# A change to a kernel

A Trainium2 kernel in raw Bass. Each change is traced through the code before it is run; then its result is given, and at the end why.

## The inputs

The reference program's inputs, by name, type and shape:

~~~text
x: float32 [512, 768]
src: int32 [8704]
dst: int32 [8704]
edge_type_3: int32 [8704]
edge_type_4: int32 [8704]
L0_gnn_W1: float32 [768, 6144]
L0_gnn_a_src1: float32 [8, 768]
L0_gnn_a_dst1: float32 [8, 768]
L0_gnn_b1: float32 [6144]
L0_gnn_W2: float32 [6144, 768]
L0_gnn_a_src2: float32 [1, 768]
L0_gnn_a_dst2: float32 [1, 768]
L0_gnn_b2: float32 [768]
L1_gnn_W1: float32 [3, 768, 768]
L1_gnn_q1: float32 [768, 4]
L1_gnn_k1: float32 [768, 4]
L1_gnn_b1: float32 [768]
L1_gnn_W2: float32 [3, 768, 768]
L1_gnn_q2: float32 [768, 1]
L1_gnn_k2: float32 [768, 1]
L1_gnn_b2: float32 [768]
L2_gnn_W1: float32 [4, 768, 768]
L2_gnn_root1: float32 [768, 768]
L2_gnn_b1: float32 [768]
L2_gnn_W2: float32 [4, 768, 768]
L2_gnn_root2: float32 [768, 768]
L2_gnn_b2: float32 [768]
L2_gnn_W3: float32 [4, 768, 768]
L2_gnn_root3: float32 [768, 768]
L2_gnn_b3: float32 [768]
L3_gnn_W1: float32 [768, 768]
L3_gnn_b1: float32 [768]
L3_gnn_W2: float32 [768, 768]
L3_gnn_b2: float32 [768]
~~~

## The kernel

This version passes the check below. Parts that the changes do not touch are left out, as marked.

~~~python
from contextlib import ExitStack
import concourse.bass as bass
import numpy as np
from concourse import mybir
F32 = mybir.dt.float32
F32R = mybir.dt.float32r
BF16 = mybir.dt.bfloat16
F16 = mybir.dt.float16
I16 = mybir.dt.int16
I32 = mybir.dt.int32
ALU = mybir.AluOpType
ACT = mybir.ActivationFunctionType
P = 128
N = 512
D = 768
E = 8704
NB = N // P
KB = D // P
# ... lines 19 to 23 left out
CH = E // P
NEG = -1.0e30
EPS_SOFTMAX = 1e-16
EPS_NORM = 1e-5
SLOPE = 0.2
GROUPS = [(0, 24), (24, 48), (48, CH)]
PACK = 2.0 ** -12
SHIFT = -0.375
ROUND = 1.5 * 2.0 ** 23
HIDDEN_ROWS = (2, 3, 5)
PAIRS = [(1, 0, 1, 0, 1), (1, 2, 3, 2, 3), (0, 0, 1, 4, 5)]
SLOT3 = 4
TOTAL = 7
BIG = 4096.0
def early_loads(nc, ctx):
# ... lines 39 to 49 stand in the diff
    hv = early[:, NB * D + 6 * HW:NB * D + 8 * HW].rearrange("p (a f) -> p a f", a=2)
    return acc, w_raw, hv
WT_PIECES = 2 * 3
WT_GROUPS = 3 * WT_PIECES // 2
EARLY_R = 1
EARLY_TILES = 4
HEAD_R = 1
LAST_R = 2
def piece_at(i):
    return i // 6, i % 6 // 2, i % 2
def count_edges(nc, shared, x, weights, edges, counts, masks, flag):
    shared["edges"] = edges
def count_and_weigh(nc, shared, x, weights, attn1, bias_rows, counts, masks, flag):
    edges, wkq, hidden_bias = shared["edges"], shared["wkq"], shared["hidden_bias"]
    with ExitStack() as ctx:
        def sb(name, shape, dt):
            return ctx.enter_context(nc.sbuf_tensor(name, shape, dt))
        def sem(name):
            return ctx.enter_context(nc.semaphore(name))
# ... lines 69 to 75 left out
        src_hot = sb("src_hot", [P, CH, N], BF16)
        early, raw_in, res_in = shared["early"]
        dst_hot = early[:].bitcast(BF16).rearrange("p (c n) -> p c n", n=N)
# ... lines 79 to 84 left out
        rel_c = sb("rel_c", [P, NB, N], F32)
        out16 = sb("out16", [P, 4, NB, N], I16)
        most = sb("most", [P, 1], F32)
        most_row = sb("most_row", [1, 1], F32)
        flag_i = sb("flag_i", [1, 1], I32)
        ident_f = shared["ident"]
        ident_b = sb("ident_b", [P, P], BF16)
        kq_cols = shared["kq_cols"]
# ... lines 93 to 99 left out
        mask = src_hot[:, 4 * NB:8 * NB]
        ps = ctx.enter_context(nc.psum_tensor("count_ps", [P, 2, NB, N], F32))
        def turned_tile(t, m):
            return ps[:, 1, m].bitcast(BF16)[:, 0:N]
        edges_in = sem("edges_in")
        setup = sem("setup")
        iota_done = sem("iota_done")
        ident_done = sem("ident_done")
        hot_ready = sem("hot_ready")
        hot_used = sem("hot_used")
        tile_read = sem("tile_read")
        rounded = sem("rounded")
        summed = sem("summed")
        unpacked = sem("unpacked")
        scaled = sem("scaled")
# ... lines 115 to 121 stand in the diff
        last_a = sem("last_a")
        c_part = sem("c_part")
        c_ready = sem("c_ready")
        has_ready = sem("has_ready")
        turned = sem("turned")
        mask_act = sem("mask_act")
        mask_dve = sem("mask_dve")
        most_ready = sem("most_ready")
        most_turned = sem("most_turned")
        flag_ready = sem("flag_ready")
        kq_in = sem("kq_in")
        hidden_in = sem("hidden_in")
        wt_in = [sem(f"wt_in{i}") for i in range(EARLY_R * WT_PIECES)]
        wt_turned = sem("wt_turned")
        wt_copied = sem("wt_copied")
        wk_done = sem("wk_done")
        wk_copied = sem("wk_copied")
        wk_turned = sem("wk_turned")
# ... lines 140 to 147 left out
        block = ctx.enter_context(nc.Block())
        @block.sync
        def _(sp):
            sp.dma_start(edge_i[:], edges).then_inc(edges_in, 16)
            for k in range(KB):
                sp.dma_start(kq_cols[:, k, :], attn1[:, :, k * P:(k + 1) * P].rearrange("s h p -> p (s h)"),
                             allow_slow_non_contiguous=True).then_inc(kq_in, 16)
            for i in range(2):
                load_piece(sp, i)
            for i, row in enumerate(HIDDEN_ROWS):
                sp.dma_start(hidden_bias[:, i, :], bias_rows[row:row + 1].rearrange("o (k p) -> p (o k)", k=KB),
                             allow_slow_non_contiguous=True).then_inc(hidden_in, 16)
            order = [(PAIRS[0][4], 1), (PAIRS[0][3], 0), (PAIRS[1][4], 1), (PAIRS[1][3], 0), (TOTAL, 3),
                     (PAIRS[2][4], 1), (PAIRS[2][3], 0), (SLOT3 + 2, 2)]
            for done, (slot, half) in enumerate(order):
                if done == 5:
                    acc, w_raw, _ = split_early(early)
                    sp.wait_ge(hot_used, spans[last][1])
                    for i in range(2, EARLY_R * WT_PIECES):
                        load_piece(sp, i)
# ... lines 168 to 184 stand in the diff
            nc.gpsimd.memset(ident_f[:], 0.0).then_inc(summed, 1)
            pool.wait_ge(summed, 1)
            nc.gpsimd.affine_select(out=ident_f[:], in_=ident_f[:], compare_op=ALU.not_equal, fill=1.0, base=0,
                                    pattern=[[-1, P]], channel_multiplier=1).then_inc(ident_done, 1)
            steps = 1
            for group in range(last):
                pair, g = divmod(group, per_pair)
                slot = group % 2
                pool.wait_ge(rounded, group + 1)
                if g == 0:
                    if pair == 2:
                        pool.wait_ge(total_done, 1)
                    nc.gpsimd.tensor_tensor(sum_a[:, pair % 2], packed[:, slot], sum_b[:, pair % 2],
                                            ALU.subtract).then_inc(unpacked, 1)
                else:
                    nc.gpsimd.tensor_tensor(packed[:, slot], packed[:, slot], whole[:, slot], ALU.subtract).then_inc(summed, 1)
                    pool.wait_ge(unpacked, group)
                    nc.gpsimd.tensor_tensor(sum_b[:, pair % 2], sum_b[:, pair % 2], whole[:, slot], ALU.add).then_inc(summed, 1)
                    steps += 2
                    pool.wait_ge(summed, steps)
                    nc.gpsimd.tensor_tensor(sum_a[:, pair % 2], sum_a[:, pair % 2], packed[:, slot],
# ... lines 206 to 217 left out
        def _(act):
            def copy(dst, src, bias=0.0, scale=1.0):
                return nc.scalar.activation(dst, src, ACT.Copy, bias=bias, scale=scale)
            to_count = dict(scale=1.0 / PACK, bias=-SHIFT * per_pair / PACK)
            for group, (_, end) in enumerate(spans):
# ... lines 223 to 228 left out
                if pair >= 0 and group % per_pair == 0:
                    act.wait_ge(unpacked, group)
                    copy(sum_a[:, pair], sum_a[:, pair], **to_count).then_inc(scaled, 1)
                    if pair:
                        act.wait_ge(pairs_stored, 32)
                    copy(out16[:, 1], sum_b[:, pair]).then_inc(out16_ready, 1)
                    act.wait_ge(scaled, pair + 1)
                    copy(out16[:, 0], sum_a[:, pair]).then_inc(out16_ready, 1)
                if group == last - 1:
                    act.wait_ge(total_done, 2)
                    copy(out16[:, 3], total[:]).then_inc(out16_ready, 1)
# ... lines 240 to 247 left out
            for m in range(NB):
                act.wait_ge(turned, m + 1)
                copy(mask[:, m], turned_tile(0, m), scale=-NEG, bias=NEG).then_inc(mask_act, 1)
            copy_weights(0, 4)
            act.wait_ge(pairs_stored, 64)
            for m in range(NB):
                act.wait_ge(last_a, m + 1)
                copy(sum_a[:, 0, m], sum_a[:, 0, m], **to_count).then_inc(scaled, 1)
            copy_weights(4, 6)
            act.wait_ge(last_b, NB)
            copy(out16[:, 1], sum_b[:, 0]).then_inc(out16_ready, 1)
            copy_weights(6, 8)
            act.wait_ge(scaled, 2 + NB)
            copy(out16[:, 0], sum_a[:, 0]).then_inc(out16_ready, 1)
            copy_weights(8, 9)
            copy_attention_weights(0)
# ... lines 264 to 273 stand in the diff
            def step(ins):
                n[0] += 1
                ins.then_inc(setup, 1)
                dve.wait_ge(setup, n[0])
            dve.wait_ge(ident_done, 1)
            nc.vector.tensor_copy(ident_b[:], ident_f[:]).then_inc(ident_done, 1)
            dve.wait_ge(iota_done, 1)
            step(nc.vector.tensor_copy(node_f[:], node_i[:]))
            dve.wait_ge(edges_in, 16)
            step(nc.vector.tensor_copy(edge_f[:], edge_i[:]))
            for pair, (kinds, type_a, type_b, _, _) in enumerate(PAIRS):
                kind = edge_f[:, 2 + kinds, :]
                step(nc.vector.tensor_scalar(first[:], kind, float(type_a), PACK, ALU.is_equal, ALU.mult))
                step(nc.vector.scalar_tensor_tensor(weight[:, pair, :], kind, float(type_b), first[:],
                                                    ALU.is_equal, ALU.add))
            def one_hot(pair, c, slot):
                if pair == 0:
                    nc.vector.tensor_scalar(src_hot[:, bass.ds(c, 1)], node_f[:], edge_f[:, 0, bass.ds(c, 1)], None, ALU.is_equal)
                nc.vector.tensor_scalar(dst_hot[:, bass.ds(slot, 1)], node_f[:], edge_f[:, 1, bass.ds(c, 1)],
                                        weight[:, pair, bass.ds(c, 1)], ALU.is_equal, ALU.mult).then_inc(hot_ready, 1)
            def round_group(group):
                pair, g = divmod(group, per_pair)
                dve.wait_ge(tile_read, NB * (group + 1))
                if g == 0 and pair == 2:
                    dve.wait_ge(total_done, 1)
                    dve.wait_ge(out16_ready, 2)
                nc.vector.tensor_scalar(sum_b[:, pair % 2] if g == 0 else whole[:, group % 2], packed[:, group % 2],
                                        ROUND, -ROUND, ALU.add, ALU.add).then_inc(rounded, 1)
            for group, (begin, end) in enumerate(spans):
                pair = group // per_pair
                lo = begin - CH * pair
                with dve.Fori(0, (end - begin) // 2) as i:
                    for half in range(2):
                        if group:
                            dve.wait_ge(hot_used, i * 2 + (spans[group - 1][0] + half + 1))
                        one_hot(pair, i * 2 + (lo + half), i * 2 + half)
# ... lines 310 to 316 left out
            slot = last % 2
            for m in range(NB):
                dve.wait_ge(tile_read, NB * last + m + 1)
                nc.vector.tensor_scalar(whole[:, slot, m], packed[:, slot, m], ROUND, -ROUND, ALU.add, ALU.add).then_inc(last_whole, 1)
            dve.wait_ge(unpacked, last)
            for m in range(NB):
                dve.wait_ge(last_whole, m + 1)
                nc.vector.tensor_tensor(packed[:, slot, m], packed[:, slot, m], whole[:, slot, m], ALU.subtract).then_inc(last_part, 1)
            for m in range(NB):
                dve.wait_ge(last_part, m + 1)
                nc.vector.tensor_tensor(sum_a[:, 0, m], sum_a[:, 0, m], packed[:, slot, m], ALU.add).then_inc(last_a, 1)
            for m in range(NB):
                nc.vector.tensor_tensor(sum_b[:, 0, m], sum_b[:, 0, m], whole[:, slot, m], ALU.add).then_inc(last_b, 1)
            for m in range(NB):
                dve.wait_ge(last_b, m + 1)
                nc.vector.tensor_tensor(rel_c[:, m], total[:, m], sum_b[:, 0, m], ALU.subtract).then_inc(c_part, 1)
            dve.wait_ge(most_turned, 1)
            step(nc.vector.tensor_reduce(most_row[:], ps[0:1, 1, 0, 0:P], mybir.AxisListType.X, ALU.max))
            nc.vector.tensor_scalar(flag_i[:], most_row[:], BIG, None, ALU.is_ge).then_inc(flag_ready, 1)
# ... lines 336 to 340 left out
            for m in range(NB):
                dve.wait_ge(c_part, m + 1)
                nc.vector.tensor_tensor(rel_c[:, m], rel_c[:, m], sum_a[:, 0, m], ALU.subtract).then_inc(c_ready, 1)
            for m in range(NB):
                dve.wait_ge(c_ready, m + 1)
                nc.vector.tensor_scalar(has_edge[:, 3 * NB + m], rel_c[:, m], 1.0, None, ALU.min).then_inc(has_ready, 1)
            for t, row in ((2, 1), (3, 3)):
                for m in range(NB):
                    dve.wait_ge(turned, NB * t + m + 1)
                    nc.vector.tensor_scalar(mask[:, NB * row + m], turned_tile(t, m), 1.0, -NEG,
                                            ALU.subtract, ALU.mult).then_inc(mask_dve, 1)
            dve.wait_ge(wkq_hi, 1)
            nc.vector.tensor_tensor(wkq[:, :, 1, 0:8 * EARLY_R], ps[:, 0, 0, 0:8 * EARLY_R * KB].rearrange("p (k v) -> p k v", k=KB),
                                    wkq[:, :, 0, 0:8 * EARLY_R].bitcast(F32), ALU.subtract).then_inc(wkq_lo, 1)
            dve.wait_ge(wkq_lo, 1)
        @block.tensor
        def _(pe):
            for group, (begin, end) in enumerate(spans):
# ... lines 359 to 374 left out
            def turn_mask(t):
                for m in range(NB):
                    if t == 0:
                        pe.wait_ge(tile_read, NB * last)
                    elif t < 3:
                        pe.wait_ge(mask_act, NB * (t - 1) + m + 1)
                    else:
                        pe.wait_ge(mask_dve, m + 1)
# ... lines 383 to 399 left out
            def weigh_weights(g):
                pe.wait_ge(wt_copied, g + 1)
                for unit in range(2 * g, 2 * g + 2):
# ... lines 403 to 408 left out
                    mm = nc.tensor.matmul(ps[0:8, 0, 2 + t // 2, column:column + 2 * P], kq_cols[:, 3 * n + ft, :],
# ... lines 410 to 416 left out
            for g in range(EARLY_R * WT_GROUPS + 1):
# ... lines 418 to 421 left out
                if g == 2:
                    pe.wait_ge(most_ready, 1)
                    pe.wait_ge(mask_act, 1)
                    nc.tensor.transpose(ps[0:1, 1, 0, 0:P], most[:], ident_f[:]).then_inc(most_turned, 1)
            pe.wait_ge(flag_ready, 1)
# ... lines 427 to 433 left out
            mm.then_inc(wk_turned, 1)
# ... lines 435 to 451 left out
                items.append((h - 1, None, s // 9))
    return items + [(HEADS1 - 1, None, 0), (HEADS1 - 1, None, 1)]
def graph_layers(nc, shared, x, weights, attn0, attn1, attn2, bias_cols, bias_rows, counts, masks, flag, kept, out):
    PASSES = 2 * WEIGHT_BLOCKS
    count_and_weigh(nc, shared, x, weights, attn1, bias_rows, counts, masks, flag)
    wkq, hidden_bias = shared["wkq"], shared["hidden_bias"]
    with ExitStack() as ctx:
        def sb(name, shape, dt):
            return ctx.enter_context(nc.sbuf_tensor(name, shape, dt))
        def sem(name):
            return ctx.enter_context(nc.semaphore(name))
        with nc.sbuf_tensor("last_raw", [P, WT_PIECES, 2, HW], F32) as last_raw:
            pass
        cols_x = sb("cols_x", [P, 2, KB, N], F32R)
        wide = [sb(f"wide{i}", [P, 2, KB * N], F32R) for i in range(3)]
# ... lines 467 to 472 stand in the diff
        xt = sb("xt", [P, 2, N], F32)
        yt = sb("yt", [P, 2, N], F32)
        v_bc = sb("v_bc", [P, N], F32)
        r_den = sb("r_den", [P, N], F32)
        alpha = sb("alpha", [P, N], F32R)
        ident = shared["ident"]
        ones = sb("ones", [P, P], F32R)
        sel = sb("sel", [P, 3 * 8], F32R)
        pick = sb("pick", [4, 2], F32R)
        b_cols = sb("b_cols", [P, HEADS0 * KB + KB], F32)
        al_part = sb("al_part", [P, 8, NB], F32)
        al = sb("al", [P, 2, 2, NB], F32)
        al1 = sb("al1", [P, 2, REL3, HEADS1, NB], F32)
        kc = sb("kc", [P, HEADS1, NB, 2], F32)
        ks = sb("ks", [P, 2, 2, NB], F32)
# ... lines 488 to 499 left out
        waited = sb("waited", [P, 1], F32)
        flag_sb = sb("flag_sb", [1, 1], I32)
# ... lines 502 to 506 left out
        vec = multi[:, 1024:1024 + 2 * D].rearrange("p (a f) -> p a f", a=2)
        vec4 = multi[:].rearrange("p (a f) -> p a f", a=NB)
        resid = multi[:].rearrange("p (m f) -> p m f", m=NB)
# ... lines 510 to 518 left out
        cnt16 = mask[:].bitcast(I16)
        kq_cols = shared["kq_cols"]
# ... lines 521 to 530 left out
        ps = ctx.enter_context(nc.psum_tensor("ps", [P, 8, N], F32))
# ... lines 532 to 574 left out
        wk_turned = sem("late_cols")
        wkq_ready = sem("wkq_ready")
# ... lines 577 to 580 left out
        turn_hi = sem("turn_hi")
        turn_lo = sem("turn_lo")
# ... lines 583 to 603 left out
        vec_in = sem("vec_in")
        cnt_in = sem("cnt_in")
        mask_in = sem("mask_in")
        b_in = sem("b_in")
        small_in = sem("small_in")
        kept_out = sem("kept_out")
        block = ctx.enter_context(nc.Block())
        @block.sync
        def _(sp):
            def load_pass(j):
                for p in range(3):
                    sp.wait_ge(w_low, j * 3 + (p - 2))
                    sp.dma_start(w_raw[:, p], weights[bass.ds(j, 1), p]).then_inc(raw_in[p], 16)
            def load_piece(i):
                _, t, n = piece_at(i)
                if i >= 4:
# ... lines 620 to 627 stand in the diff
                load_pass(j)
            sp.wait_ge(turn_done, KB)
            for i in range(4):
                load_piece(i)
            load_pass(4)
            load_pass(5)
            for i in range(4, WT_PIECES):
                load_piece(i)
            with sp.Fori(6, 30) as j:
                load_pass(j)
            sp.wait_ge(prod_done, 4 * 26)
            for i in range(WT_PIECES):
                _, t, n = piece_at(i)
                sp.dma_start(last_raw[:, i], weights[32 + 2 * LAST_R + n, t]).then_inc(last_in, 16)
            with sp.Fori(30, PASSES) as j:
# ... lines 643 to 648 stand in the diff
                pool.wait_ge(sel_done, i + 1)
                nc.gpsimd.affine_select(out=sel_f, in_=sel_f, compare_op=ALU.not_equal, fill=1.0, base=-first,
                                        pattern=[[-1, 24]], channel_multiplier=1).then_inc(sel_done, 1)
            def low_of(dst, whole, high):
                return nc.gpsimd.tensor_tensor(dst, whole, high.bitcast(F32), ALU.subtract)
            def weights_low(slot, count):
                for p in range(3):
                    pool.wait_ge(w_high, count + (p + 1))
                    low_of(w_pair[:, slot, 1, 2 * p:2 * p + 2, :], w_raw[:, p],
                           w_pair[:, slot, 0, 2 * p:2 * p + 2, :]).then_inc(w_low, 1)
            def relation_low(first_tile, first_pass):
                for r in range(REL3):
                    for u in range(8):
                        n, m = u // 4, u % 4
                        part = slice(n * HW, (n + 1) * HW)
# ... lines 664 to 667 left out
            with pool.Fori(0, 17) as i:
                for slot in range(2):
                    weights_low(slot, i * 6 + 3 * slot)
            relation_low(64, 34)
            items = relational_items()
            for i, (h, s, c) in enumerate(items):
# ... lines 674 to 694 left out
            with pool.Fori(23, PASSES // 2) as i:
                for slot in range(2):
                    weights_low(slot, i * 6 + 3 * slot)
        @block.tensor
        def _(pe):
            def product(j, m, left, free, value, turned=None):
                if free is not None:
                    pe.wait_ge(free, value)
# ... lines 703 to 712 left out
            def turn_small(table, width):
                for m in range(NB):
                    mm = nc.tensor.transpose(ps[0:width, 6, m * P:(m + 1) * P], table[:, m, :], ident[:])
                mm.then_inc(misc_done, 1)
            def turn_source():
                for m in range(NB):
                    mm = nc.tensor.transpose(ps[0:2, 6, m * P:(m + 1) * P], kc[:, 0, m, :], ident[:])
                mm.then_inc(misc_done, 1)
            def spread_source():
                nc.tensor.matmul(ps[:, 7, :], ones[0:2, :], q_rows[0:2, :], start=True, stop=True).then_inc(misc_done, 1)
            def spread_uv():
                nc.tensor.matmul(ps[:, 7, :], pick[:, 0:1].to_broadcast([4, P]), q_rows, start=True, stop=True)
                nc.tensor.matmul(ps[:, 6, :], pick[:, 1:2].to_broadcast([4, P]), q_rows, start=True, stop=True).then_inc(misc_done, 1)
            def turn(count, ready=None):
                for f in range(KB):
                    if f >= 4:
                        pe.wait_ge(turn_lo, count + f - 3)
                    for m in range(NB):
                        if f == 0 and ready is not None:
                            pe.wait_ge(acc_ready, ready + m + 1)
                        mm = nc.tensor.transpose(ps[:, 4 + f % 4, m * P:(m + 1) * P], acc[:, m, f * P:(f + 1) * P], ident[:])
# ... lines 734 to 741 stand in the diff
                for unit in range(2 * g, 2 * g + 2):
                    i, ft = unit // 3, unit % 3
                    if ft == 0 and base == 0:
                        pe.wait_ge(wt_in[i % 4], 16 * (i // 4 + 1))
                    raw = last_raw[:, i] if base else wt_raw[:, i % 4]
                    for a in range(2):
                        column = (unit % 2) * 2 * P + a * P
                        mm = nc.tensor.transpose(ps[:, 4 + g % 2, column:column + P], raw[:, a, ft * P:(ft + 1) * P], ident[:])
                mm.then_inc(wt_turned, 1)
            def weigh_weights(g, base=0):
                pe.wait_ge(wt_copied, base + g + 1)
                for unit in range(2 * g, 2 * g + 2):
                    i, ft = unit // 3, unit % 3
                    _, t, n = piece_at(i)
                    column = (t % 2) * 2 * P
                    end = n == 1 and ft == 2
                    mm = nc.tensor.matmul(ps[0:8, t // 2, column:column + 2 * P], kq_cols[:, 3 * n + ft, :],
# ... lines 759 to 769 left out
            def turn_late_weights():
# ... lines 771 to 776 left out
                mm.then_inc(wk_turned, 1)
# ... lines 778 to 892 left out
            def turn_last_weights():
                pe.wait_ge(wk_hi, 2)
                for k in range(KB):
                    mm = nc.tensor.transpose(ps[:, 4, 8 * k:8 * (k + 1)], hv_rows[0:8, k * P:(k + 1) * P], ident[0:8, 0:8])
                mm.then_inc(wk_turned, 1)
# ... lines 898 to 927 left out
            turn(KB, ready=0)
# ... lines 929 to 935 left out
            def attention_rows():
                pe.wait_ge(wkq_ready, 4)
                for k in range(KB):
                    nc.tensor.matmul(ps[0:48, 6, :], wkq[:, k, :, :].rearrange("p a v -> p (a v)"), cols_x[:, 0, k, :],
                                     start=(k == 0), stop=(k == KB - 1), skip_group_check=True)
                    mm = nc.tensor.matmul(ps[0:24, 6, :], wkq[:, k, 0, :], cols_x[:, 1, k, :],
# ... lines 942 to 955 left out
            def turn_all_uv():
                pe.wait_ge(uv_ready, 10)
                for m in range(NB):
                    mm = nc.tensor.transpose(ps[0:48, 6, m * P:(m + 1) * P], uvc[:, 48 * m:48 * (m + 1)], ident[:])
# ... lines 960 to 1073 left out
                turn_small(uvc_of[2], 4)
            def spread_last_uv():
                pe.wait_ge(q_ready, 36)
                spread_uv()
            pe.wait_ge(rows_low, 32)
            pe.wait_ge(rows_ready, 88)
            row_sums(rows[0], prob_sets[0], 140, tile_copied, 109, 8, {2: last_source, 3: spread_last_source})
            pe.wait_ge(den_read, 2)
            pe.wait_ge(rows_low, 40)
            row_sums(rows[1], prob_sets[1], 144, row_read, 13, 16, {1: turn_last_uv, 2: spread_last_uv})
            pe.wait_ge(den_read, 3)
            pe.wait_ge(rows_low, 48)
            row_sums(rows[2], prob_sets[0], 148, row_read, 21, 24)
            def turn_back(ready, count):
                pe.wait_ge(ready, count + 1)
# ... lines 1089 to 1094 stand in the diff
                    t = number * KB + f
                    if t >= 2:
                        pe.wait_ge(y_done, t - 1)
                    if number < REL4 and f == 1:
                        pe.wait_ge(deg_read, number + 1)
                    if back is not None:
                        if f == 1:
                            turn_back(scaled, back - first_back + KB - 1)
                        pe.wait_ge(back_lo, back + f + 1)
                    bank = ps[:, 4 + f % 2, :]
                    nc.tensor.matmul(bank, rows[0][:, 0, 0, f * P:(f + 1) * P], prob[:, 0, 0, :], start=True, stop=False)
                    with pe.If(many > 0):
                        for s in range(NB):
                            for a in range(2):
                                nc.tensor.matmul(bank, rows[0][:, a, s, f * P:(f + 1) * P], prob[:, 1, s, :], start=False, stop=False)
# ... lines 1110 to 1189 left out
        def _(act):
            def copy(dst, src):
                return nc.scalar.activation(dst, src, ACT.Copy)
            def split_high(j, slot, wait=True):
                for p in range(3):
                    act.wait_ge(raw_in[p], j * 16 + 16)
                    if p == 0 and wait:
                        act.wait_ge(prod_done, j * 4 - 4)
                    copy(w_pair[:, slot, 0, 2 * p:2 * p + 2, :], w_raw[:, p]).then_inc(w_high, 1)
# ... lines 1199 to 1219 left out
            def exponential(w, slot, bias):
                act.wait_ge(x_pre, w + 1)
                nc.scalar.activation(xt[:, slot], xt[:, slot], ACT.Exp, bias=bias).then_inc(x_exp, 1)
            def elu_exponential(w, slot, y, bias, part=slice(0, P)):
                act.wait_ge(x_pre, w + 1)
                nc.scalar.activation(xt[part, slot], xt[part, slot], ACT.Exp)
# ... lines 1226 to 1240 left out
            def head(h, parity, j_rows, j_out, with_next, with_last):
                if with_next:
# ... lines 1243 to 1260 left out
                    act.dma_start(vec, attn0[bass.ds(h + 2, 1)].partition_broadcast(P)).then_inc(vec_in, 16)
# ... lines 1262 to 1276 left out
                else:
# ... lines 1278 to 1280 left out
                    act.wait_ge(wk_turned, 1)
                    late = ps[:, 3, 0:16 * KB].rearrange("p (k a v) -> p k a v", k=KB, a=2)
                    for a in range(2):
                        copy(wkq[:, :, a, 8 * HEAD_R:8 * (HEAD_R + 1)], late[:, :, a, :]).then_inc(wkq_ready, 1)
# ... lines 1285 to 1294 left out
            act.dma_start(vec, attn0[1:2].partition_broadcast(P)).then_inc(vec_in, 16)
# ... lines 1296 to 1304 left out
                copy(rows[0][:, 0, m, :], acc[:, m, :]).then_inc(rows_top, 1)
            copy_weights(0, 2, WT_GROUPS)
            copy_rows(41, 2)
            copy_weights(2, 7, WT_GROUPS)
            copy_rows(43, 4)
            copy_weights(7, 8, WT_GROUPS)
            copy_v(44)
            for s in range(NB + 1):
                if s < NB:
                    exponential(80 + s, s % 2, ks[:, 0, 1, s:s + 1])
                if s == 0:
                    copy_weights(8, 9, WT_GROUPS)
                if s >= 1:
                    high(80 + s - 1, y_tiles[(s - 1) % 2], prob[:, 0, s - 1, :])
# ... lines 1319 to 1327 stand in the diff
            def keep(layer):
# ... lines 1329 to 1336 stand in the diff
            act.dma_start(mask[:], masks[1]).then_inc(mask_in, 16)
            keep(0)
            turn(KB)
            act.wait_ge(kept_out, 16)
            act.dma_start(acc_flat[:, 2048:].bitcast(BF16).rearrange("p (m n) -> p m n", m=NB), masks[2]).then_inc(mask2_in, 16)
            items = relational_items()
            def exp_item(i):
                if i < len(items):
                    h, s, c = items[i]
                    if c is None:
                        exponential(W_AT + i, i % 2, ks1[:, 1, s // 4, h, s % 4:s % 4 + 1])
                    else:
                        f, part = PIECES[2 * h + c]
                        elu_exponential(W_AT + i, i % 2, y_ring1[i % 3], b_cols[part, HEADS0 * KB + f:HEADS0 * KB + f + 1], part)
            def high_item(i):
# ... lines 1352 to 1365 left out
            for r in range(REL3):
                for u in range(8):
                    n, m = u // 4, u % 4
                    t = 8 * r + u
                    if t == 7:
                        act.wait_ge(max_done, 13)
                        act.dma_start(mask[:], masks[3]).then_inc(mask_in, 16)
                        for i in range(REL3):
                            act.dma_start(count16[i], counts[SLOT3 + i]).then_inc(cnt_in, 16)
# ... lines 1375 to 1399 left out
            act.dma_start(acc[:, 0:2], attn2.partition_broadcast(P)).then_inc(vec_in, 16)
            act.dma_start(mask[:], masks[1]).then_inc(mask_in, 16)
            for r in range(REL3):
                for u in range(8):
# ... lines 1404 to 1409 left out
                    if r and u == 7:
                        act.wait_ge(max_done, 21 + r)
                        act.dma_start(mask[:], masks[1 + r]).then_inc(mask_in, 16)
# ... lines 1413 to 1433 left out
            act.dma_start(b_row, bias_rows[1:2].partition_broadcast(P)).then_inc(b_in, 16)
            act.dma_start(resid, kept).then_inc(res_in, 16)
            act.dma_start(cnt16, counts[0]).then_inc(cnt_in, 16)
            def count_high(number):
                act.wait_ge(cnt_in, 16 * (4 + number))
# ... lines 1439 to 1443 left out
            def load_count(number, matrix):
                act.wait_ge(cnt_lo, number)
                act.dma_start(cnt16, matrix).then_inc(cnt_in, 16)
# ... lines 1447 to 1452 left out
            load_count(1, counts[1])
# ... lines 1454 to 1462 left out
            def finish_columns(i, j, next_weights, keep_columns):
                for f in range(KB + 1):
                    if f < KB:
                        act.wait_ge(prod_done, 4 * j + (f + 1 + (f + 1) // 3))
                        bias = hidden_bias[:, i, f:f + 1]
# ... lines 1468 to 1475 left out
            for layer in range(3):
                j = 44 + 10 * layer
                if layer == 2:
                    act.wait_ge(b_used, 2)
                    act.dma_start(b_row, bias_rows[4:5].partition_broadcast(P)).then_inc(b_in, 16)
                for r in range(REL4):
# ... lines 1482 to 1484 left out
                    if r + 1 < REL4:
                        count_high(4 * layer + r + 2)
                        load_count(4 * layer + r + 2, counts[TOTAL if layer == 2 and r == 2 else (r + 2) % REL4])
                    elif layer == 2:
                        act.wait_ge(y_lo, KB * 12)
                        act.wait_ge(kept_out, 32)
                        act.dma_start(resid, kept).then_inc(res_in, 16)
                        act.wait_ge(diag_added, 1)
                        count_high(13)
                    else:
                        count_high(4 * layer + 5)
                        load_count(4 * layer + 5, counts[1])
# ... lines 1497 to 1513 left out
            act.dma_start(b_row, bias_rows[6:7].partition_broadcast(P)).then_inc(b_in, 16)
            edge_high(12, cols_y[0])
            act.wait_ge(kept_out, 48)
            act.dma_start(resid, kept).then_inc(res_in, 16)
# ... lines 1518 to 1525 left out
        def _(dve):
# ... lines 1527 to 1538 left out
            def copy(dst, src):
                return nc.vector.tensor_copy(dst, src)
# ... lines 1541 to 1549 left out
            def split_tile(q, m, n, dst, dots, dotted=None):
# ... lines 1551 to 1559 left out
                for v, (vector, total) in enumerate(dots):
# ... lines 1561 to 1575 left out
            def maxima(misc, total, done, tiles=None, bank=7, spread=misc_done, mask=mask):
# ... lines 1577 to 1580 left out
                for m in range(NB):
                    ins = nc.vector.tensor_tensor_reduce(out=(xt, yt)[m // 2][:, m % 2], in0=ps[:, bank, :], in1=mask[:, m, :], scale=1.0,
                                                         scalar=-3.0e38, op0=ALU.add, op1=ALU.max, accum_out=total[:, m:m + 1])
                ins.then_inc(max_done, 1)
                dve.wait_ge(max_done, done)
# ... lines 1586 to 1601 left out
            def exponent(w, slot, source, u, v, first=False):
                if not first:
                    dve.wait_ge(x_mid, w - 1)
                nc.vector.scalar_tensor_tensor(xt[:, slot], u, source, v, ALU.add, ALU.max).then_inc(x_pre, 1)
            def weigh(w, slot, y, count, before=None):
# ... lines 1607 to 1609 left out
                nc.vector.scalar_tensor_tensor(y, xt[:, slot], 1.0, count, ALU.min, ALU.mult).then_inc(x_mid, 1)
# ... lines 1611 to 1613 left out
            def elu_start(read, slot, y, bank, bias, before, part=slice(0, P)):
# ... lines 1615 to 1617 left out
                nc.vector.tensor_scalar(xt[part, slot], y[part], bias, 0.0, ALU.add, ALU.min).then_inc(x_pre, 1)
            def elu_end(w, slot, y, part=slice(0, P)):
                dve.wait_ge(x_exp, w + 1)
                nc.vector.scalar_tensor_tensor(y[part], xt[part, slot], -1.0, y[part],
                                               ALU.add, ALU.max).then_inc(x_mid, 1)
            def denominators(bank):
                mark(nc.vector.tensor_scalar(r_den[:], bank, EPS_SOFTMAX, None, ALU.add))
                wait_steps()
                nc.vector.reciprocal(r_den[:], r_den[:]).then_inc(rd_done, 1)
            turn(0)
            dve.wait_ge(consts, 1)
            nc.vector.memset(pick_f, 0.0).then_inc(consts, 1)
            dve.wait_ge(consts, 2)
            mark(nc.vector.memset(pick_f[0:2, 0:1], 1.0))
            wait_steps()
            mark(nc.vector.tensor_scalar(pick_f[:, 1:2], pick_f[:, 0:1], -1.0, 1.0, ALU.mult, ALU.add))
            wait_steps()
            mark(copy(ones[:], ones_f))
            dve.wait_ge(sel_done, 5)
            mark(nc.vector.memset(alpha[32:64, :].bitcast(F32), 0.0))
            copy(sel[:], sel_f).then_inc(sel_done, 1)
# ... lines 1639 to 1647 stand in the diff
            def product_tile(j, u, into_first=False):
                n, m = u // 4, u % 4
                part = slice(n * HW, (n + 1) * HW)
                dve.wait_ge(prod_done, j * 4 + (u + 1))
                if into_first:
                    copy(acc[:, m, part], ps[:, m, 0:HW]).then_inc(acc_added, 1)
                else:
                    add(acc[:, m, part], acc[:, m, part], ps[:, m, 0:HW]).then_inc(acc_added, 1)
            def prob_slot(h, parity, s, with_last=True):
                if s < NB:
                    exponent(h * 10 + s, s % 2, ks[:, parity, 0, s:s + 1], ps[:, 7, :], v_bc[:], first=not with_last and s < 2)
                if 1 <= s <= NB:
                    weigh(h * 10 + (s - 1), (s - 1) % 2, y_tiles[(s - 1) % 2], count16[0][:, s - 1, :],
                          before=None if not with_last and s <= 2 else h * 10 + (s - 2))
                if s >= 2:
# ... lines 1663 to 1670 left out
            def head(h, parity, j_rows, j_out, with_next, with_last):
                if with_next:
                    dve.wait_ge(vec_in, h * 16 + 32)
# ... lines 1674 to 1694 left out
                    nc.vector.memset(acc, 0.0).then_inc(acc_added, 8)
                dve.wait_ge(misc_done, h * 5 + 5)
                denominators(ps[:, 6, :])
                dve.wait_ge(rd_done, h + 1)
                for s in range(KB + 2):
                    if s < KB:
                        dve.wait_ge(agg_done, h * 6 + (s + 1))
                        elu_start(h * 6 + s, s % 2, y_tiles[s % 3], ps[:, 4 + s % 2, :],
                                  b_cols[:, bass.ds(h * KB + s, 1)], h * 10 + (4 + max(s - 2, 0)))
                    if 1 <= s <= KB:
                        elu_end(h * 10 + (4 + s - 1), (s - 1) % 2, y_tiles[(s - 1) % 3])
                    if s >= 2:
                        low(h * 10 + (4 + s - 2), y_tiles[(s - 2) % 3], cols_y[0][:, 1, s - 2, :], cols_y[0][:, 0, s - 2, :])
            dve.wait_ge(vec_in, 16)
            for u in range(8):
# ... lines 1710 to 1715 stand in the diff
            with dve.Fori(0, 3) as i:
                for odd in range(2):
                    base[0], local[0] = i * (2 * HEAD_STEPS) + (first_steps + odd * HEAD_STEPS), 0
                    h = i * 2 + (1 + odd)
                    head(h, 1 - odd, h * 4, h * 4 + 2, True, True)
                    assert local[0] == HEAD_STEPS, local
            base[0], local[0] = first_steps + 6 * HEAD_STEPS, 0
            head(7, 1, None, 28, False, True)
            dve.wait_ge(vec_in, 144)
            dve.wait_ge(x_lo, 80)
            for u in range(8):
                product_tile(30, u)
                if u >= NB:
                    m = u - NB
                    dve.wait_ge(acc_added, 64 + u + 1)
                    wait_steps()
                    for v in range(2):
                        mark(dot((xt_row, yt_row)[v], acc[:, m, :], vec[:, v], 0.0, al[:, 0, v, m:m + 1]))
# ... lines 1734 to 1754 left out
            def add_bias_to_residual(layer):
                dve.wait_ge(res_in, 16 * (2 + layer))
                dve.wait_ge(b_in, 16 * B_ROW_AT[layer])
                for m in range(NB):
                    ins = add(resid[:, m, :], resid[:, m, :], b_row)
# ... lines 1760 to 1788 left out
            def attention_rows(u):
# ... lines 1790 to 1792 left out
                nc.vector.scalar_tensor_tensor(acc[:, m, part], ps[:, m, 0:HW], zc[:, 1, m:m + 1], resid[:, m, part],
                                               ALU.mult, ALU.add).then_inc(row_read, 1)
                dve.wait_ge(row_read, u + 1)
            def relation_rows(u):
# ... lines 1797 to 1802 left out
                mark(nc.vector.scalar_tensor_tensor(acc[:, m, part], acc[:, m, part], zc[:, 1, m:m + 1], resid[:, m, part],
# ... lines 1804 to 1806 left out
            dve.wait_ge(wkq_ready, 3)
            sub(wkq[:, :, 1, 8 * LAST_R:], ps[:, 4, 0:8 * KB].rearrange("p (k v) -> p k v", k=KB),
                f32(wkq[:, :, 0, 8 * LAST_R:])).then_inc(wkq_ready, 1)
# ... lines 1810 to 1829 left out
            def scale_sources(r, heads):
                span = slice(0, heads)
                for i, by in enumerate((1.0 - SLOPE, SLOPE)):
# ... lines 1833 to 1835 left out
            for i in range(REL3 * HEADS1):
# ... lines 1837 to 1839 left out
                else:
                    dve.wait_ge(mask_in, 32 + 8 * r)
                maxima(i + 1, mx1[:, r, h], 10 + i, 84, bank=(7, 4)[i % 2], spread=spread_done, mask=mask2 if r == 1 else mask)
                if i == 0:
# ... lines 1844 to 1848 left out
                    for s, by in enumerate((1.0 - SLOPE, SLOPE)):
                        mark(nc.vector.tensor_scalar(ks1[:, s], al1[:, 0], by, None, ALU.mult))
            relation_uv(HEADS1)
            dve.wait_ge(cnt_in, 64)
# ... lines 1853 to 1900 left out
            def relation_logits(r, misc, done, tiles):
                maxima(misc, mx1[:, r, 0], done, tiles)
# ... lines 1903 to 1930 left out
            dve.wait_ge(vec_in, 160)
            for r in range(REL3):
                for u in range(8):
                    if r and u == 0:
                        dve.wait_ge(mask_in, 16 * (3 + r))
# ... lines 1936 to 1955 left out
            dve.wait_ge(mask_in, 16 * 6)
# ... lines 1957 to 2006 left out
            for layer in range(3):
                for r in range(REL4):
# ... lines 2009 to 2020 left out
                    else:
                        dve.wait_ge(cnt_in, 16 * 17)
                        for m in range(NB):
                            ins = add(cnt16[:, m, m * P:(m + 1) * P], cnt16[:, m, m * P:(m + 1) * P], ident[:])
# ... lines 2025 to 2039 left out
            for m in range(NB):
                mark(add(acc[:, m, :], acc[:, m, :], resid[:, m, :]))
# ... lines 2042 to 2062 left out
            norm(3, lambda u: gcn_tile(u, resid))
def kernel(**inputs):
    import concourse.bacc as bacc
    from concourse.bass_utils import run_bass_kernel_spmd
    a = {name: np.ascontiguousarray(value) for name, value in inputs.items()}
    first0 = a["L0_gnn_W1"].reshape(D, HEADS0, D)
    second0 = a["L0_gnn_W2"].reshape(HEADS0, D, D)
    order = [first0[:, 0], first0[:, 1]]
    for h in range(HEADS0 - 2):
        order += [first0[:, h + 2], second0[h]]
    order += [second0[6], second0[7], *a["L1_gnn_W1"], *a["L1_gnn_W2"]]
    for i in "123":
        order += [a["L2_gnn_root" + i], *a["L2_gnn_W" + i]]
    order += [a["L3_gnn_W1"], a["L3_gnn_W2"]]
    weights = np.stack(order).reshape(WEIGHT_BLOCKS, 3, 2, P, 2, HW).transpose(0, 4, 1, 3, 2, 5)
    arrays = {
# ... lines 2079 to 2081 left out
        "attn0": np.stack([np.concatenate([a["L0_gnn_a_src1"], a["L0_gnn_a_src2"]]),
# ... lines 2083 to 2089 left out
    arrays = {name: np.ascontiguousarray(value) for name, value in arrays.items()}
# ... lines 2091 to 2094 left out
    counts = nc.dram_tensor("counts", [8, P, NB, N], I16).ap()
    masks = nc.dram_tensor("masks", [4, P, NB, N], BF16).ap()
    flag = nc.dram_tensor("flag", [1, 1], I32).ap()
    kept = nc.dram_tensor("kept", [P, NB, D], F32).ap()
    with ExitStack() as ctx:
        shared = early_loads(nc, ctx)
        count_edges(nc, shared, dram["x_rows"], dram["weights"], dram["edges"], counts, masks, flag)
        graph_layers(nc, shared, dram["x_rows"], dram["weights"], dram["attn0"], dram["attn1"], dram["attn2"],
                     dram["bias_cols"], dram["bias_rows"], counts, masks, flag, kept, out)
    got = run_bass_kernel_spmd(nc, [arrays], core_ids=[0]).results[0]["out"]
    return got.reshape(P, NB, D).transpose(1, 0, 2).reshape(N, D)
~~~

## The check

Each version is built for the chip and then run in the instruction-level simulator with its race detector on. The run must end, and the outputs must be finite and agree with the reference within bounds. A version can fail by a data race, a semaphore race, a deadlock, NaN or inf, wrong values, a read of memory that it has not written, or a refusal by the build. The simulator fills memory that was never written with NaN and refuses most reads of bytes that still belong to an earlier tile.

## Change 1, to the kernel above

~~~diff
--- before.py
+++ after.py
@@ -39,11 +39,13 @@
     early = ctx.enter_context(nc.sbuf_tensor("early", [P, NB * D + 8 * HW], F32))
     raw_in = [ctx.enter_context(nc.semaphore(f"raw_in{p}")) for p in range(3)]
     res_in = ctx.enter_context(nc.semaphore("res_in"))
+    stored = ctx.enter_context(nc.semaphore("stored"))
+    last_stored = ctx.enter_context(nc.semaphore("last_stored"))
     wkq = ctx.enter_context(nc.sbuf_tensor("wkq", [P, KB, 2, 3 * 8], F32R))
     kq_cols = ctx.enter_context(nc.sbuf_tensor("kq_cols", [P, KB, 8], F32))
     hidden_bias = ctx.enter_context(nc.sbuf_tensor("hidden_bias", [P, 3, KB], F32))
     ident = ctx.enter_context(nc.sbuf_tensor("ident", [P, P], F32))
-    return {"early": (early, raw_in, res_in), "ident": ident, "wkq": wkq, "kq_cols": kq_cols, "hidden_bias": hidden_bias}
+    return {"early": (early, raw_in, res_in), "stores": (stored, last_stored), "ident": ident, "wkq": wkq, "kq_cols": kq_cols, "hidden_bias": hidden_bias}
 def split_early(early):
     acc = early[:, 0:NB * D].rearrange("p (m f) -> p m f", m=NB)
     w_raw = early[:, NB * D:NB * D + 6 * HW].rearrange("p (t a f) -> p t a f", t=3, a=2)
@@ -115,7 +117,7 @@
         total_done = sem("total_done")
         out16_ready = sem("out16_ready")
         pairs_stored = sem("pairs_stored")
-        stored = sem("stored")
+        stored, last_stored = shared["stores"]
         last_whole = sem("last_whole")
         last_part = sem("last_part")
         last_b = sem("last_b")
@@ -168,17 +170,19 @@
                     sp.dma_start(acc, x).then_inc(res_in, 16)
                     for p in range(3):
                         sp.dma_start(w_raw[:, p], weights[0, p]).then_inc(raw_in[p], 16)
-                sp.wait_ge(out16_ready, done + 1)
-                sp.dma_start(counts[slot], out16[:, half]).then_inc(pairs_stored if done < 4 else stored, 16)
-            for r, (ready, value) in enumerate(((mask_act, NB), (mask_dve, NB), (mask_act, 2 * NB), (mask_dve, 2 * NB))):
-                if r == 3:
-                    sp.wait_ge(flag_ready, 1)
-                    sp.dma_start(flag, flag_i[:]).then_inc(stored, 16)
-                sp.wait_ge(ready, value)
-                sp.dma_start(masks[r], mask[:, r * NB:(r + 1) * NB]).then_inc(stored, 16)
+                if done == 5:
+                    sp.wait_ge(mask_act, NB)
+                    sp.dma_start(masks[0], mask[:, 0:NB]).then_inc(last_stored, 16)
+                if done < 7:
+                    sp.wait_ge(out16_ready, done + 1)
+                    sp.dma_start(counts[slot], out16[:, half]).then_inc(pairs_stored if done < 4 else stored, 16)
+            sp.wait_ge(flag_ready, 1)
+            sp.dma_start(flag, flag_i[:]).then_inc(last_stored, 16)
             sp.wait_ge(hidden_in, 16 * 3)
             sp.wait_ge(pairs_stored, 16 * 4)
-            sp.wait_ge(stored, 16 * (len(order) - 4 + 5))
+            for r, ready, value in ((2, mask_act, 2 * NB), (1, mask_dve, NB), (3, mask_dve, 2 * NB)):
+                sp.wait_ge(ready, value)
+                sp.dma_start(masks[r], mask[:, r * NB:(r + 1) * NB]).then_inc(last_stored, 16)
         @block.gpsimd
         def _(pool):
             nc.gpsimd.iota(node_i[:], pattern=[[1, N]], base=0, channel_multiplier=0).then_inc(iota_done, 1)
@@ -264,10 +268,12 @@
             for m in range(NB):
                 act.wait_ge(turned, NB + m + 1)
                 copy(mask[:, 2 * NB + m], turned_tile(1, m), scale=-NEG, bias=NEG).then_inc(mask_act, 1)
+            act.wait_ge(c_ready, NB)
+            copy(out16[:, 2], rel_c[:]).then_inc(out16_ready, 1)
             act.wait_ge(wk_turned, 1)
             copy(wkq[:, :, 0, 0:8 * EARLY_R], ps[:, 0, 0, 0:8 * EARLY_R * KB].rearrange("p (k v) -> p k v", k=KB)).then_inc(wkq_hi, 1)
-            act.wait_ge(c_ready, NB)
-            copy(out16[:, 2], rel_c[:]).then_inc(out16_ready, 1)
+            act.wait_ge(out16_ready, 8)
+            act.dma_start(counts[SLOT3 + 2], out16[:, 2]).then_inc(last_stored, 16)
         @block.vector
         def _(dve):
             n = [0]
@@ -467,6 +473,7 @@
         prob = sb("prob", [P, 2, NB, N], F32R)
         w_pair = sb("w_pair", [P, 2, 2, KB, HW], F32R)
         early, raw_in, res_in = shared["early"]
+        stored, last_stored = shared["stores"]
         acc, w_raw, hv = split_early(early)
         multi = sb("multi", [P, NB * D], F32)
         mask = sb("edge_mask", [P, NB, N], BF16)
@@ -620,8 +627,10 @@
                     sp.wait_ge(wt_turned, (3 * (i - 4) + 2) // 2 + 1)
                 sp.dma_start(acc_flat[:, 768 * (i % 4):768 * (i % 4 + 1)], weights[32 + 2 * HEAD_R + n, t]).then_inc(wt_in[i % 4], 16)
             sp.dma_start(b_cols[:], bias_cols).then_inc(small_in, 16)
+            sp.wait_ge(stored, 16 * 3)
+            sp.dma_start(vec, attn0[0:1].partition_broadcast(P)).then_inc(vec_in, 16)
+            sp.wait_ge(last_stored, 16 * 6)
             sp.dma_start(flag_sb[:], flag).then_inc(small_in, 16)
-            sp.dma_start(vec, attn0[0:1].partition_broadcast(P)).then_inc(vec_in, 16)
             sp.dma_start(count16[0], counts[TOTAL]).then_inc(cnt_in, 16)
             sp.dma_start(mask[:], masks[0]).then_inc(mask_in, 16)
             for j in range(1, 4):
@@ -643,6 +652,7 @@
                 load_pass(j)
         @block.gpsimd
         def _(pool):
+            pool.wait_ge(last_stored, 16 * 6)
             nc.gpsimd.memset(ones_f, 1.0).then_inc(consts, 1)
             nc.gpsimd.memset(sel_f, 0.0).then_inc(sel_done, 1)
             for i, first in enumerate((0, 24, 64, 88)):
@@ -734,8 +744,6 @@
                     mm.then_inc(turn_done, 1)
             pe.wait_ge(res_in, 16)
             turn(0)
-            pe.wait_ge(small_in, 32)
-            many = pe.value_load(flag_sb[0:1, 0:1], min_val=0, max_val=1)
             def turn_weights(g, base=0):
                 if g >= 2:
                     pe.wait_ge(wt_copied, base + g - 1)
@@ -1089,6 +1097,8 @@
                 for m in range(NB):
                     mm = nc.tensor.transpose(ps[:, SUM_BANK[count % KB], m * P:(m + 1) * P], cols[:, count % KB, m * P:(m + 1) * P], ident[:])
                 mm.then_inc(back_done, 1)
+            pe.wait_ge(small_in, 32)
+            many = pe.value_load(flag_sb[0:1, 0:1], min_val=0, max_val=1)
             def edge_sums(number, cnt, back=None, scaled=cols_done, first_back=0):
                 pe.wait_ge(cnt_lo, cnt)
                 for f in range(KB):
@@ -1319,9 +1329,6 @@
                 if s == 2:
                     act.wait_ge(wk_done, 2)
                     copy(hv_rows[0:8, :], ps[0:8, 0:2, :].rearrange("p b n -> p (b n)")[:, 0:D]).then_inc(wk_hi, 1)
-            act.wait_ge(wk_turned, 2)
-            last_cols = ps[:, 4, 0:8 * KB].rearrange("p (k v) -> p k v", k=KB)
-            copy(wkq[:, :, 0, 8 * LAST_R:], last_cols).then_inc(wkq_ready, 1)
             def norm(layer):
                 act.wait_ge(var_ready, layer + 1)
                 nc.scalar.activation(sd[:, 0], stat[:, :, 1], ACT.Sqrt).then_inc(sd_ready, 1)
@@ -1329,8 +1336,11 @@
                 act.wait_ge(acc_ready, NB * (layer + 1))
                 act.dma_start(kept, acc).then_inc(kept_out, 16)
             act.wait_ge(x_lo, 84)
+            act.dma_start(resid, x).then_inc(res_in, 16)
             act.dma_start(b_row, bias_rows[0:1].partition_broadcast(P)).then_inc(b_in, 16)
-            act.dma_start(resid, x).then_inc(res_in, 16)
+            act.wait_ge(wk_turned, 2)
+            last_cols = ps[:, 4, 0:8 * KB].rearrange("p (k v) -> p k v", k=KB)
+            copy(wkq[:, :, 0, 8 * LAST_R:], last_cols).then_inc(wkq_ready, 1)
             act.wait_ge(b_used, B_ROW_AT[0])
             split_high(33, 1)
             norm(0)
@@ -1639,9 +1649,6 @@
             copy(pick[:], pick_f).then_inc(consts, 1)
             dve.wait_ge(consts, 3)
             dve.wait_ge(sel_done, 6)
-            dve.wait_ge(small_in, 32)
-            dve.wait_ge(mask_in, 16)
-            dve.wait_ge(cnt_in, 16)
             def rows_tile(x_head, parity, u):
                 split_tile(x_head * 8 + u, u % 4, u // 4, rows[parity],
                            [(vec[:, v], al[:, parity, v]) for v in range(2)])
@@ -1710,6 +1717,9 @@
                 rows_tile(0, 0, u)
             dve.wait_ge(rows_ready, 8)
             source_columns(al[:, 0, 0], (ks[:, 0, 0], ks[:, 0, 1]))
+            dve.wait_ge(small_in, 32)
+            dve.wait_ge(mask_in, 16)
+            dve.wait_ge(cnt_in, 16)
             head(0, 0, 2, None, True, False)
             base[0], local[0] = local[0], 0
             first_steps = base[0]
~~~

### Trace

1. The hunks in order.
 - `early_loads`: semaphores `stored` and `last_stored` are now allocated outside both phases and shared.
 - Phase one takes both from `shared`.
 - SP tail: the mask 0 store moves before the count store of `done == 5`. The eighth count store leaves SP. The flag store and masks 2, 1, 3 go to `last_stored`. The wait on `stored` is dropped.
 - ACT tail: the `out16[:, 2]` copy moves before the wkq copy, and ACT issues the last count store.
 - Phase two takes the semaphores. SP loads `vec` after `stored >= 48`, and the flag, counts and mask after `last_stored >= 96`.
 - Pool waits `last_stored >= 96` first.
 - PE: the `small_in` wait and `value_load` move down to `edge_sums`.
 - ACT: the `resid`/`b_row` loads swap, and the last wkq copy moves after them.
 - DVE: the waits on `small_in`, `mask_in`, `cnt_in` move after `source_columns`.

2. Count of stores. `order` has 8 entries. done 0..3 go to `pairs_stored` (64). done 4, 5, 6 go to `stored` (48). On `last_stored`: mask 0, flag, masks 2, 1, 3 and ACT's count make six, 96. Both waits ask for the complete total, so no partial sum of DMAs in flight can satisfy them. The Trainium skill's DMA page says only the full count means all data landed; 48 and 96 are full.

3. Does SP deadlock in phase one? At done 5 it first loads pieces after `hot_used`, then waits `mask_act >= 4`. ACT makes those four increments before `copy_weights(0, 4)`, after its `out16[:, 3]` copy, which is out16_ready 5. ACT then waits `pairs_stored >= 64`, which SP issued at done 0..3. The mask 0 copies need `turned`, PE transposes of tile 0. Those need `tile_read >= NB*last` and whatever lines 383 to 399 ask. In the old order mask 0 came after all counts, but ACT issued the copies before out16_ready 6 anyway. The wt pieces are started before this wait. No cycle.

4. ACT tail: the rel_c copy now precedes the wkq_hi copy. Its wait is `c_ready >= 4`, produced by DVE before the `wkq_hi` wait. DVE reaches c_ready after `most_turned`, `last_b` and lines 336 to 340, and the mask tiles 2 and 3 come after it. Nothing there needs wkq_hi. `most_turned` needs PE at g == 2 and `mask_act >= 1`. `out16[:, 2]` has its own slot, whose earlier content is none from the printed list: slots 1, 0 are pairs, 3 is total, 2 is the last. ACT's `act.wait_ge(out16_ready, 8)`: eight increments, pair 0 two, pair 1 two, total one, pair 2 two, rel_c one. All are ACT's own copies, so its DMA reads landed data.

5. Are `hidden_in` and `pairs_stored` still waited at SP? Yes. What did `stored` protect at the end of phase one? It let the phase-one SBUF (out16, mask, flag_i) be reused by phase two. A `Block` ends with engines meeting; the DMAs in flight are now not waited. The reads in flight are of out16[:,1], [:,0], [:,3] (`stored`), and mask rows 0, 1, 2, 3, flag_i, out16[:,2] (`last_stored`). Phase two's tensors alias those addresses, so each early writer needs an order.

6. Addresses, bytes per partition. Phase one: src_hot is CH*N*2 = 68*1024 = 69632 (after lines 69 to 75, which are left out). mask lies in src_hot, tiles 16..31, bytes 16384..32768. Phase two begins at the same base: `last_raw` is allocated then freed, so cols_x begins there: 2*6*512*4 = 24576. wide[i] are each 24576, three reaching 98304. Then lines 467 on: prob is 2*4*512*4 = 16384, to 114688 if nothing lies between; w_pair 2*2*6*HW*4 with HW = 384 is 36864, to 151552. multi is 12288 to 163840, mask 4096 to 167936, then xt, yt 4096 each to 176128, v_bc, r_den, alpha 2048 each, ones 512, and so on.

7. Phase-one layout: lines 69 to 75 hold edge_i, edge_f, node_i, weight, perhaps: edge_i 3*68*4 = 816 and so on, roughly 8 KB. Then src_hot 69632, reaching about 78K. Lines 79 to 84 probably hold packed, whole, sum_a, sum_b, total: 16384 + 16384 + 16384 + 16384 + 8192, about 73728, to about 151K. rel_c 8192 follows, to about 160K; then out16, 4*4*512*2 = 16384, to about 176K; then most, most_row, flag_i, ident_b. Mask is therefore at about 24K..41K, inside cols_x and wide[0]. out16 lies near multi, mask, xt, yt. These are estimates since the lines are left out.

8. Who writes the mask region first? cols_x is written by `turn(0)` in phase two: DVE's first call is `turn(0)`, and ACT's high half likewise. Mask row stores 1, 2, 3 come last from SP. PE's `turn(0)` needs `res_in >= 16`, whose load is issued in phase one, and from f = 4 on `turn_lo` from DVE's `turn(0)`. Is anything making ACT or DVE wait for `last_stored`? Printed `last_stored` waits are only SP's and Pool's. Turn writes to cols_x[:, 0, k] (ACT, high) and cols_x[:, 1, k] (DVE, low), with k up to 5, i.e. bytes 0..24576 above the base. Mask begins at base + prelude + 16384.

9. Does the prelude push mask past cols_x? The prelude must be at least 8192. Items needed before src_hot: edge_i [P,4?,CH] and edge_f. `edge_f[:, 2 + kinds, :]` with kinds 0 or 1 gives four rows: 4*68*4 = 1088 each, so 2176. node_i and node_f [P, N] are 2048 each if 4-byte, 4096. first 272, weight 3*272 = 816. Sum 2176+4096+272+816 = 7360. That gives mask start 23744 with fp32 node_f, which is below 24576 by 832 bytes. These dtypes and the order lie in the seven left-out lines, which hold about six tensors plus perhaps `last`/`spans`.10. Question: does cols_x reach mask row 0? The estimate says perhaps, by less than a kilobyte, in the last slice cols_x[:, 1, 5]. Mask row 0's store is issued at done 5, long before, but its issue does not prove it read; `last_stored` at 96 does. The deciding prelude (lines 69 to 75) is left out and holds more lines than the six tensors counted, so the overlap is not shown. Rows 1 to 3 start 4096 bytes later, past cols_x in any case.

11. Other early writers. ACT's `split_high(0)` writes w_pair, at 114688..151552, ahead of the estimated out16 start 158912. The `vec` slice of multi is 155648..161792, overlapping out16[:, 0]; it is loaded after `stored >= 48`, which covers that. It ends below the estimated out16[:, 2] at 167104. `mask` and count16 loads come after 96. `b_cols` lies near 183K, beyond out16 and flag_i. Products need Pool's `w_low`, and Pool starts behind 96, so writers of wide tiles fed by products are ordered. DVE waits `consts >= 1` straight after `turn(0)`, also behind Pool's wait. The wait on `vec_in >= 16` puts later yt_row writes behind `stored`.

12. Flag read: PE's `small_in >= 32` moved together with `value_load`, ahead of `edge_sums`, the printed user of `many`. b_cols plus flag give exactly 32. DVE's moved waits stand before `head(0, ...)`, the first printed user of mask, count16 and b_cols; `rows_tile` and `source_columns` use none of the three.

13. ACT's last wkq copy now follows `x_lo >= 84`. It reads PSUM bank 4, and DVE reads that bank after `wkq_ready >= 3`, with PE's `attention_rows` behind 4. DVE's x_lo increments to 84 come from probability tiles and need no wkq_ready in the printed lines. PE fires wk_turned after `wk_hi >= 2`, which ACT still does at s == 2. No cycle is visible. `res_in` and `b_in` are separate semaphores, so the swap changes no count.

14. DRAM order: counts, masks and flag are read by SP behind both waits; later ACT loads follow data that depends on `mask_in` and `cnt_in` through DVE. That closes.

15. Weighing: no count or cycle fails. The riskiest access is the `turn(0)` write of cols_x beside the mask 0 store in flight, closed only by layout; elsewhere `pool.wait_ge(last_stored, 16 * 6)` closes the reuse through `w_low` and `consts`. The forecast is a pass, with a data race as the remaining risk.

Verdict before the run: it passes the check (chance of passing: 64 in 100).

### Result

The version failed with a data race.

~~~text
RaceCondition: Single-core race (core 0)
WRITE(cols_x) without proper synchronization with prior op READ(src_hot) that updates last_stored to 16, but this WRITE only waited on last_stored >= 0. The prior op is SDMA packets on HWDGE queue of SP (qSPDynamicHW) engines 0,1,2,3,4,5,6,7,8,9,10,11,12,13,14,15 (#25 on engine 0).
Prior Instruction I-84 :  SP DMACopy wait:S[mask_act]>=4 out=[dt.bfloat16@masks_set:[[2048, 128], [1, 2048]]] in=[dt.bfloat16@src_hot_set+8192:[[34816, 128], [1, 2048]]] queue=qSPDynamicHW mode=Copy oob_is_err=True cce_op=AluOpType.bypass single_packet=False ant_dge_precooked=True  update:S[last_stored]+=16
Current Instruction I-13246 : DVE TensorTensor wait:S[turn_hi]>=6 out=[dt.float32r@cols_x_set+5632:[[6144, 128], [1, 512]]] in=[dt.float32@ps_set+2560:[[4096, 128], [1, 512]], dt.float32@cols_x_set+2560:[[6144, 128], [1, 512]]] op=AluOpType.subtract  update:S[turn_lo]++1
~~~

## Trying a fix

Steps 9 and 10 found it. The current write, `cols_x_set+5632`, is `cols_x[:, 1, 5]`; the prior read, `src_hot_set+8192`, is mask 0's store, `last_stored` only at 16. Dropping the wait on `stored` exposed it. DVE needs the full 96 before `turn(0)`; 16 could mix stores.

~~~diff
--- before.py
+++ after.py
@@ -1635,4 +1635,5 @@
                 wait_steps()
                 nc.vector.reciprocal(r_den[:], r_den[:]).then_inc(rd_done, 1)
+            dve.wait_ge(last_stored, 16 * 6)
             turn(0)
             dve.wait_ge(consts, 1)
~~~

The wait for all six stores puts mask 0's read before every DVE write of phase two. All six are issued in phase one, so no cycle arises and no count changes. ACT's half of `cols_x` ends at byte 12288, short of the mask. The remaining risk is a second race that this one hid, such as a write beside the stores counted on `stored`, or a fault in the moved ACT copy of `wkq`. Chance of passing: 77 in 100.

The patched version passed the check.

The run confirms that the missing order was DVE's and leaves no other fault that the check reports; a second race of DVE with one of the six stores would be cured by the same wait. The patched version was not run on a chip. That DVE writes nothing in phase two before the new wait rests partly on left-out lines. It cures the fault but orders more than needed: `turn(0)` also waits for the flag, three masks and ACT's count, and gives up that overlap. Counting mask 0 on `stored`, with both totals changed and DVE waiting for the full count of `stored` before `turn(0)`, is untried. "Steps 9 and 10 found it" is too much: step 10 wrote "not shown".

## Why change 1 failed

Before the change, `sp.wait_ge(stored, 16 * (len(order) - 4 + 5))`, 144 for nine stores, held SP inside the first block until every such read was done.

The deciding rule is in the Trainium skill's DMA page: of the values of a DMA's semaphore, only the full completion increment shows that all data landed, and here DVE had waited for none of it before `turn(0)`. A chip has the same missing order and could store altered mask bytes; whether the timing ever allows it is not run.

The trace in hindsight. Step 10 went wrong. It said "so the overlap is not shown", although step 9 had reached 23744 against 24576, an overlap of 832 bytes in the very slice that the message names. It assumed without evidence that another tensor would push `src_hot` higher. The uses of `edge_i`, `edge_f`, `node_i`, `node_f`, `first` and `weight` account for the 7360 bytes, if all are four bytes wide, and the printed waits gave the other half: no `last_stored` wait ahead of DVE's `turn(0)`. The declarations stand in left-out lines, so the message, and not the sum, settles the overlap.

Step 15 then called the access "closed only by layout" although the only layout worked out left it open, and still forecast a pass. Step 7's `edge_i` of 3*68*4 is also wrong; step 9's four rows follow from `edge_f[:, 2 + kinds, :]`.

Step 10's statement that rows 1 to 3 lie past `cols_x` is not tested by the patched version, in which DVE waits for those stores too. Steps 2 and 4 recount correctly.

To carry over. When a wait for stores moves from the end of one block into some engines of the next, list each store's source bytes against the first writes of every engine that has neither the wait nor an order after an engine that has it. An overlap computed from the printed uses stands until a printed line removes it.
